# A change to a kernel

A Trainium2 kernel in Tile for eight cores. Each change is traced through the code before it is run; then its result is given, and at the end why.

## The reference

~~~python
import numpy as np
import jax
import jax.numpy as jnp
def _softmax(x, axis=-1):
    return jax.nn.softmax(x, axis=axis)
def _gelu(x):
    return jax.nn.gelu(x, approximate=True)
def _silu(x):
    return jax.nn.silu(x)
def _sigmoid(x):
    return jax.nn.sigmoid(x)
def _layernorm(x, axis=-1, eps=1e-05):
    m = jnp.mean(x, axis=axis, keepdims=True)
    v = jnp.var(x, axis=axis, keepdims=True)
    return (x - m) / jnp.sqrt(v + eps)
def _scatter_add(tgt, idx, src, axis=0):
    return tgt.at[idx].add(src)
def _segment_sum(src, seg, n):
    return jax.ops.segment_sum(src, seg, n)
kernel_name = 'mk_rec_standalone_d1_rec_r8_cd14e1'
def setup_float32(seed: int=0):
    np.random.seed(seed)
    _w = jnp.asarray
    def _rec_inputs():
        import jax
        import jax.numpy as jnp
        _rk = jax.random.key(0)
        r_F = -7.10856e-05 + 0.999911 * jax.random.normal(jax.random.fold_in(_rk, 1), (2048, 64, 128), jnp.float32)
        return r_F
    r_F = _rec_inputs()
    def _L0_rec_setup():
        import jax, jax.numpy as jnp
        import numpy as np
        B, NF, D = (1024, 64, 128)
        key = jax.random.key(0)
        k1, k2, k3, k4 = jax.random.split(key, 4)
        F = jax.random.normal(k1, (B, NF, D), dtype=jnp.float32)
        W = jax.random.normal(k2, (NF, NF, D), dtype=jnp.float32) * 0.05
        K_w = jax.random.normal(k3, (D, D), dtype=jnp.float32) * (1.0 / np.sqrt(D))
        Q_w = jax.random.normal(k4, (D, D), dtype=jnp.float32) * (1.0 / np.sqrt(D))
        return {'F': F, 'W': W, 'K_w': K_w, 'Q_w': Q_w}
    _L0_rec_all = _L0_rec_setup()
    _L0_rec_in = {k: v for k, v in _L0_rec_all.items() if k in ('W', 'K_w', 'Q_w')}
    del _L0_rec_all
    return {'r_F': r_F, 'L0_rec_W': _L0_rec_in['W'], 'L0_rec_K_w': _L0_rec_in['K_w'], 'L0_rec_Q_w': _L0_rec_in['Q_w']}
def reference_float32(r_F, L0_rec_W, L0_rec_K_w, L0_rec_Q_w):
    import jax
    import jax.numpy as jnp
    def _L0_rec_ref(F, W, K_w, Q_w):
        import jax, jax.numpy as jnp
        import numpy as np
        B, NF, D = (1024, 64, 128)
        Kf = jnp.einsum('bjd,ed->bje', F, K_w)
        S = jnp.einsum('bid,bjd->bij', F, Kf)
        out = jnp.einsum('bij,ijd->bid', S, W)
        out = out + jnp.einsum('bid,ed->bie', F, Q_w)
        return out
    y = _L0_rec_ref(r_F, L0_rec_W, L0_rec_K_w, L0_rec_Q_w)
    return y
_drawn_inputs = setup_float32
def setup_float32(seed=0):
    import zlib
    import numpy as np
    out = dict(_drawn_inputs(seed))
    spreads = {}
    factors = {}
    for name, (base, spread) in spreads.items():
        noise = np.random.default_rng([zlib.crc32(name.encode()), seed]).standard_normal(out[name].shape)
        drawn = base * np.exp(spread * noise) if base else spread * noise
        out[name] = jnp.asarray(drawn.astype(out[name].dtype))
    for name, factor in factors.items():
        out[name] = (out[name] * factor).astype(out[name].dtype)
    return out
def setup_inputs():
    return {k: jnp.asarray(v).astype(jnp.bfloat16) for k, v in setup_float32(0).items()}
def reference(**inputs):
    out = reference_float32(**{k: v.astype(jnp.float32) for k, v in inputs.items()})
    return jax.tree.map(lambda v: v.astype(jnp.bfloat16), out)
~~~

## The kernel

This version passes the check below.

~~~python
import contextlib
import numpy as np
from concourse import mybir
import concourse.bass as bass
from concourse.kernels.custom_comms.operand import get_peer_info
from concourse.libnrt import PhysicalAddress
from concourse.replica_groups import logical_to_physical_core_id
from concourse.masks import make_identity
BF = mybir.dt.bfloat16
F32 = mybir.dt.float32
ET = mybir.EngineType
NF, D = 64, 128
ROUNDS = [16] + [32] * 8 + [16]
NE = 3
NR = len(ROUNDS)
EARLY = sum(ROUNDS[:NE])
RU = 4
FBUFS = 2
FIRST = [(0, 0, 0), (0, 0, 1), (0, 2, 0), (0, 0, 4), (0, 1, 1), (0, 1, 4), (0, 2, 1),
         (0, 3, 0), (0, 2, 4), (0, 3, 1), (0, 3, 4), (1, 0, 0),
         (1, 0, 1), (1, 2, 0), (1, 0, 4), (1, 1, 1), (1, 1, 4), (1, 2, 1), (2, 0, 0), (1, 2, 4)]
UNITS = [(r, slice(t, t + 8)) for r, nb in enumerate(ROUNDS) for t in range(0, nb // 2, 8)]
ORDER = [0, 1, 4, 5, 2, 3, 6, 7]
def place(arm):
    return ORDER.index(arm.logical % 8)
def places(r):
    return range(8) if r < NE else sorted(ORDER.index(q) for q in range(1, 5)) if r == NR - 1 else range(1, 8)
def groups(u):
    return [(1, 4), (4, 8)] if u < 9 else [(1, 8)]
def pieces(u):
    t = UNITS[u][1].start
    cuts = {0: [0, 2, 4, 6, 8], 1: [0, 2, 4, 8], 3: [0, 8]}.get(u, [0, 4, 8] if u < 6 else [0, 8])
    return [slice(t + a, t + b) for a, b in zip(cuts, cuts[1:])]
def input_shard_spec():
    return {}
def diag(ap, step, n):
    l = [list(x) for x in ap.ap]
    return bass.AP(ap.tensor, ap.offset, l[:2] + [[step, n]] + l[2:])
def rank_pa(arm, rank):
    logical = arm.logical - arm.logical % 8 + rank
    phys = logical_to_physical_core_id(logical, arm.node_id_4)
    return PhysicalAddress.from_phys(phys, node_id=arm.node_id_4)
def batch0(q, r):
    n = ROUNDS[r]
    if r < NE:
        return 8 * sum(ROUNDS[:r]) + q * n
    if r == NR - 1:
        return 8 * EARLY + (ORDER[q] - 1) * n
    return 8 * EARLY + 4 * ROUNDS[-1] + 7 * sum(ROUNDS[NE:r]) + ((q if r == NE else ORDER[q]) - 1) * n
def rows(x, b0, nb):
    return x[b0:b0 + nb].rearrange("b (h t) d -> (b h) t d", t=nb // 2)
def kernel(tc, ins, outs):
    nc = tc.nc
    F, W, Kw, Qw = ins["r_F"], ins["L0_rec_W"], ins["L0_rec_K_w"], ins["L0_rec_Q_w"]
    out = outs[0]
    with contextlib.ExitStack() as es:
        E = es.enter_context
        const = E(tc.sbuf_pool(name="const", bufs=1))
        opool = E(tc.sbuf_pool(name="opool", bufs=1))
        work = E(tc.sbuf_pool(name="work", bufs=1))
        loads = E(tc.sbuf_pool(name="loads", bufs=1))
        rpool = E(tc.sbuf_pool(name="rpool", bufs=1))
        psum = E(tc.psum_pool(name="psum", bufs=1))
        osb = [opool.tile([128, nb // 2, D], BF, name=f"o{r}") for r, nb in enumerate(ROUNDS)]
        recv = [rpool.tile([128, 7, 8, D], BF, name=f"recv{k}") for k in range(RU)]
        wt = [const.tile([128, 16, D], BF, name=f"wt{k}") for k in range(2)]
        wsh = [const.tile([128, 2, D], BF, name=f"wsh{k}") for k in range(2)]
        ksb = const.tile([128, D], BF, name="ksb")
        qsb = const.tile([128, D], BF, name="qsb")
        qT = const.tile([128, D], BF, name="qT")
        ident = const.tile([128, 128], BF, name="ident")
        warm = const.tile([128, 512], BF, name="warm")
        scr = const.tile([128, 8], BF, name="scr")
        fts = {}
        def f_tile(r):
            T = ROUNDS[r] // 2
            bufs = 1 if T == 8 else FBUFS
            fts[r] = loads.tile([128, T, D], BF, name=f"f{T}", tag=f"f{T}", bufs=bufs)
        for r in range(NE + 1):
            f_tile(r)
        pid = nc.scalar.partition_id()
        lsem = [tc.alloc_semaphore(f"ld{k}") for k in range(2)]
        def load_f(r):
            f_tile(r)
            n = ROUNDS[r]
            with tc.tile_critical(name=f"load{r}", done={(lsem[r % 2], 16): [fts[r]]}):
                nc.scalar.dma_start(
                    out=fts[r][:], in_=rows(F[bass.ds(pid * n + batch0(0, r), n)], 0, n),
                    cond=(pid != 0), cond_hint=True).then_inc(lsem[r % 2], 16)
        E(tc.manual_schedule())
        NU = len(UNITS)
        NC = NU - RU
        NP = sum(len(groups(u)) * len(pieces(u)) for u in range(RU))
        cc = E(tc.collective(replica_groups=[list(range(8))], shared_outs=[x[:] for x in recv] + [x[:] for x in wt],
                             sems=NP + RU + 3, alternate_barrier_sems=True))
        it = iter(cc.sems)
        rs = [[[next(it) for _ in groups(u)] for _ in pieces(u)] for u in range(RU)]
        for u in range(RU, NU):
            rs.append([p[-len(groups(u)):] for p in rs[u - RU][-len(pieces(u)):]])
        cs = [next(it) for _ in range(RU)]
        wsem = [next(it) for _ in range(2)]
        done = next(it)
        nc.gpsimd.dma_start(out=ksb[:], in_=Kw[:, :])
        make_identity(nc, ident[:])
        nc.vector.memset(warm[:], 0.0)
        nc.gpsimd.dma_start(out=qsb[:], in_=Qw[:, :])
        nc.scalar.copy(scr[:], warm[:, 0:8])
        st = {nb: [const.tile([128, 32, 128], BF, name=f"st{nb}_{k}") for k in range(nb // 16)] for nb in (16, 32)}
        nc.vector.memset(st[16][0][:], 0.0)
        nc.gpsimd.memset(st[32][0][:], 0.0)
        def after(x, y):
            tc.add_manual_dep(x.ins, y.ins.name, mybir.DependencyInfo(
                mybir.DependencyClass.Sync, mybir.DependencyReason.DATA))
        for arm in tc.SwitchCoreId([ET.SP], n=128):
            me = arm.logical % 8
            f0, f1 = (rows(F, batch0(place(arm), r), ROUNDS[r]) for r in range(2))
            for h in range(2):
                nc.sync.dma_start(out=fts[0][:, h * 4:h * 4 + 4], in_=f0[:, h * 4:h * 4 + 4])
            for k in range(2):
                for h in range(2):
                    i0 = h * 32 + (me // 2) * 8 + k * 4 + (me % 2) * 2
                    last_shard = nc.sync.dma_start(out=wsh[k][h * 64:h * 64 + 64],
                                                   in_=W[i0:i0 + 2].rearrange("i j d -> j i d"))
                nc.sync.dma_start(out=fts[1][:, k * 8:k * 8 + 8], in_=f1[:, k * 8:k * 8 + 8])
        for k in range(2):
            inc = cc.remote_dma_broadcast_einops(wt[k][:].rearrange("p (r u) d -> p r (u d)", r=8),
                                                 wsh[k][:].rearrange("p u d -> p (u d)"),
                                                 remote_sem=wsem[k], repeat="R p f -> S p R f", local_sem=done)
            cc.wait_inc(wsem[k], inc, acquire=[wt[k][:]])
        nc.gpsimd.memset(st[32][1][:], 0.0)
        def evac(e, o, i):
            return nc.vector.tensor_copy(o, i) if e == 0 else nc.scalar.copy(o, i)
        pw = psum.tile([128, 512], F32, name="pw", tag="o1")
        def filler(n):
            for _ in range(n):
                nc.tensor.matmul(pw[:, 0:128], warm[:, 0:128], warm[:, 0:128], start=True, stop=True)
        ctx, left = {}, {}
        def begin(r):
            nb = ROUNDS[r]
            c = dict(nb=nb, T=nb // 2, nih=128 // nb, A=64 // nb, g={})
            c["ft"] = work.tile([128, nb, 64], BF, name="ft", tag="ft", bufs=3)
            c["ftc"] = c["ft"][:].rearrange("d b i -> d (b i)")
            c["ftf"] = c["ft"][:].rearrange("d b (h t) -> d (b h) t", t=c["T"])
            c["S"] = st[nb][r % len(st[nb])]
            ctx[r] = c
        def TR(r, k, tag=None):
            c = ctx[r]
            if r == 0:
                for h in range(2):
                    p = psum.tile([128, 4, 128], BF, name="pft", tag=f"{('ft', 's')[h]}{k}")
                    for t in range(2):
                        nc.tensor.transpose(p[:, t, :], fts[r][:, k * 4 + h * 2 + t, :], ident[:])
                    t0 = k * 4 + h * 2
                    evac(h, c["ftf"][:, :, t0:t0 + 2].rearrange("d p t -> d t p"), p[:, 0:2])
                return
            p = psum.tile([128, 4, 128], BF, name="pft", tag=tag or f"ft{k % 2}")
            for t in range(4):
                nc.tensor.transpose(p[:, t, :], fts[r][:, k * 4 + t, :], ident[:])
            evac(k % 2, c["ftf"][:, :, k * 4:k * 4 + 4].rearrange("d p t -> d t p"), p[:])
        def G(r, ch, tag=None):
            c = ctx[r]
            c["g"][ch] = g = work.tile([128, 512], BF, name="g", tag=f"g{ch % 2}", bufs=2)
            n = 256 if r == 0 else 512
            for h in range(512 // n):
                pg = psum.tile([128, n], F32, name="pg", tag=f"{('g', 'ft')[ch]}{h}" if r == 0 else tag or f"g{ch % 2}")
                b = ch * 512 + h * n
                nc.tensor.matmul(pg[:], ksb[:], c["ftc"][:, b:b + n], start=True, stop=True)
                evac(ch % 2 if r else h, g[:, h * n:(h + 1) * n], pg[:])
        def SS(r, ch, tag=None):
            c = ctx[r]
            A, T, nih, e, g = c["A"], c["T"], c["nih"], ch % 2, c["g"][ch]
            ps = psum.tile([128, 4, 128], F32, name="ps", tag=tag or f"s{e}")
            for q in range(4):
                b = ch * 512 + q * 128
                nc.tensor.matmul(ps[:, q, :], c["ftc"][:, b:b + 128], g[:, q * 128:q * 128 + 128],
                                 start=(q == 0), stop=(q == 3))
            n = T // (2 if r == 0 else 1)
            for t0 in range(0, T, n):
                for bp in range(2):
                    for ihp in range(2):
                        hs = slice(ihp * 64, ihp * 64 + 64)
                        c0 = bp * 64 + ihp * 32
                        src = ps[bp * 64:bp * 64 + 64, :, c0:c0 + 32].rearrange(
                            "p q (a t) -> p q a t", a=A)[:, :, :, t0:t0 + n]
                        b0 = ch * 8 + bp
                        base = c["S"][hs, t0 * A:(t0 + n) * A:A].rearrange("p t (b h) -> p h b t", h=nih)[
                            :, ihp * A, b0:ch * 8 + 8:2]
                        evac(e, diag(base, 128 + 1, A), src)
        def O(r, k, hs=None):
            c = ctx[r]
            A, T, S = c["A"], c["T"], c["S"]
            n = 2 if r == 0 or (r, k) == (1, 0) else 4
            for h in hs or range(4 // n):
                po = psum.tile([128, n, 128], F32, name="po", tag=f"o{(k + h + (n == 2 and r)) % 2}")
                t0 = k * 4 + h * n
                for t in range(n):
                    nc.tensor.matmul(po[:, t, :], c["ftf"][:, :, t0 + t], qT[:], start=(t == 0), stop=False)
                for t in range(n):
                    for a in range(A):
                        x = a * T + t0 + t
                        nc.tensor.matmul(po[:, t, :], S[:, (t0 + t) * A + a, :],
                                         wt[(x >> 2) & 1][:, (x >> 3) * 4 + (x & 3), :],
                                         start=False, stop=(t == n - 1 and a == A - 1))
                left[r, k, h] = evac(1 if (r, k) == (0, 1) else (k + h) % 2, osb[r][:, t0:t0 + n, :], po[:])
        def C(r):
            return ROUNDS[r] // 8
        def run(items):
            for x in items:
                x[0](*x[1:])
        def load(r):
            if NE < r < NR:
                load_f(r)
        def load_next(r):
            for arm in tc.SwitchCoreId([ET.SP], n=128):
                me = place(arm)
                if me in places(r):
                    src = rows(F, batch0(me, r), ROUNDS[r])
                    n = 8 if me else 16
                    for t in range(0, 16, n):
                        ld = nc.sync.dma_start(out=fts[r][:, t:t + n], in_=src[:, t:t + n])
                        after(ld, left[r - 2, t // 8, 0] if me else last_shard)
        def q_transpose():
            pq = psum.tile([128, 128], BF, name="pq", tag="g0")
            nc.tensor.transpose(pq[:], qsb[:], ident[:])
            nc.scalar.copy(qT[:], pq[:])
        run([(filler, 18), (begin, 0), (TR, 0, 0), (TR, 0, 1), (filler, 6),
             (G, 0, 0), (G, 0, 1), (SS, 0, 0), (q_transpose,), (SS, 0, 1),
             (filler, 2), (begin, 1), (TR, 1, 0), (TR, 1, 1), (O, 0, 0),
             (TR, 1, 2, "g0"), (TR, 1, 3, "g1"), (O, 0, 1, [0]), (load_next, 2),
             (G, 1, 0, "ft0"), (G, 1, 1, "ft1"), (G, 1, 2), (G, 1, 3),
             (SS, 1, 0), (SS, 1, 1), (O, 0, 1, [1]), (SS, 1, 2, "ft0"), (SS, 1, 3, "ft1"),
             (begin, 2), (TR, 2, 0, "g0"), (TR, 2, 1, "g1"), (O, 1, 0), (TR, 2, 2), (TR, 2, 3), (O, 1, 1), (load_next, 3),
             (G, 2, 0), (G, 2, 1), (O, 1, 2), (SS, 2, 0), (SS, 2, 1), (G, 2, 2), (G, 2, 3), (O, 1, 3),
             (SS, 2, 2), (SS, 2, 3), (load, 4), (begin, 3), (TR, 3, 0), (TR, 3, 1), (O, 2, 0), (TR, 3, 2), (TR, 3, 3),
             (O, 2, 1), (G, 3, 0), (G, 3, 1), (begin, 4), (O, 2, 2), (SS, 3, 0), (SS, 3, 1), (G, 3, 2), (G, 3, 3),
             (TR, 4, 0), (TR, 4, 1), (O, 2, 3), (SS, 3, 2), (SS, 3, 3), (TR, 4, 2), (TR, 4, 3), (load, 5)])
        def has(f, r, k):
            if r < NR and k < C(r):
                f(r, k)
        for r in range(3, NR):
            if r + 2 < NR:
                begin(r + 2)
            O(r, 0)
            has(G, r + 1, 0), has(G, r + 1, 1)
            O(r, 1)
            has(O, r, 2)
            has(SS, r + 1, 0), has(SS, r + 1, 1)
            has(O, r, 3)
            has(G, r + 1, 2), has(G, r + 1, 3)
            has(TR, r + 2, 0), has(TR, r + 2, 1)
            has(SS, r + 1, 2), has(SS, r + 1, 3)
            has(TR, r + 2, 2), has(TR, r + 2, 3)
            load(r + 3)
        SP = nc.sync
        def store(r, q0, q1, buf, ts):
            nb, T, n = ROUNDS[r], ROUNDS[r] // 2, q1 - q0
            b0 = batch0(q0, r)
            dst = out[b0:b0 + n * nb].rearrange("(q b) (h t) d -> q (b h) t d", q=n, t=T)
            dst = dst.rearrange("q p t d -> p q t d")[:, :, ts]
            SP.dma_start(out=dst.rearrange("p q t d -> p q (t d)"), in_=buf.rearrange("p q t d -> p q (t d)"))
        for arm in tc.SwitchCoreId([ET.Pool, ET.SP], n=128):
            me = place(arm)
            if me == 0:
                peers = {q: (rank_pa(arm, ORDER[q]), get_peer_info(arm.pa, rank_pa(arm, ORDER[q])).peer_dma_mask)
                         for q in range(1, 8)}
                inc = [0] + [bin(get_peer_info(pa, arm.pa).peer_dma_mask).count("1") for pa, _ in peers.values()]
                cc.wait_entry_barrier(synchronizes=[x[:] for x in recv])
                def arrive(u):
                    r, ts = UNITS[u]
                    for k, p in enumerate(pieces(u)):
                        for (q0, q1), sem in zip(groups(u), rs[u][k]):
                            cc.wait_inc(sem, sum(inc[q] for q in range(q0, q1) if q in places(r)), acquire=[
                                recv[u % RU][:, q0 - 1:q1 - 1, p.start - ts.start:p.stop - ts.start]])
                acks = 0
                for u in range(RU):
                    arrive(u)
                todo = {}
                for u, (r, ts) in enumerate(UNITS):
                    for k, p in enumerate(pieces(u)):
                        for q0, q1 in ([(0, 1)] if r < NE else []) + groups(u):
                            todo[u, k, q0] = (q1, p)
                for u in range(2):
                    todo[u, 0, 0] = (1, slice(0, todo.pop((u, 1, 0))[1].stop))
                order = FIRST + [x for x in todo if x not in FIRST]
                for n, (u, k, q0) in enumerate(order):
                    r, ts = UNITS[u]
                    buf = recv[u % RU]
                    q1, p = todo[u, k, q0]
                    step = max(1, 8 // (p.stop - p.start))
                    for q in range(q0, q1, step):
                        if q not in places(r):
                            continue
                        e = min(q + step, q1)
                        src = buf[:, q - 1:e - 1, p.start - ts.start:p.stop - ts.start] if q else osb[r][:, p].unsqueeze(1)
                        store(r, q, e, src, p)
                    if u in [x[0] for x in order[n + 1:]]:
                        continue
                    if u < NC:
                        for q in places(UNITS[u + RU][0]):
                            if q:
                                pa, m = peers[q]
                                cc.remote_sem_update(cs[u % RU], pid=pa.pnc, routing_id=pa.rid,
                                                     dma_engine_mask=m & -m, release=[buf[:]], local_sem=done)
                                acks += 1
                        arrive(u + RU)
                cc.wait_inc(done, acks + 2 * nc.gpsimd.remote_dma_broadcast_local_sem_inc, block_collective=True)
            else:
                dst = rank_pa(arm, 0)
                m = get_peer_info(arm.pa, dst).peer_dma_mask
                sent = 0
                for u, (r, ts) in enumerate(UNITS):
                    if me not in places(r):
                        continue
                    if u >= RU:
                        cc.wait_inc(cs[u % RU], 1, block_collective=True)
                    for k, p in enumerate(pieces(u)):
                        sem = rs[u][k][[q0 <= me < q1 for q0, q1 in groups(u)].index(True)]
                        cc.remote_dma(recv[u % RU][:, me - 1, p.start - ts.start:p.stop - ts.start], osb[r][:, p],
                                      remote_sem=sem, pid=dst.pnc, routing_id=dst.rid, dma_engine_mask=m, local_sem=done)
                        sent += bin(m).count("1")
                cc.wait_inc(done, sent + 2 * nc.gpsimd.remote_dma_broadcast_local_sem_inc, block_collective=True)
~~~

## The check

Each version is built for the chip and then run in the instruction-level simulator with its race detector on. The run must end, and the outputs must be finite and agree with the reference within bounds. A version can fail by a data race, a semaphore race, a deadlock, NaN or inf, wrong values, a read of memory that it has not written, or a refusal by the build. The simulator fills memory that was never written with NaN and refuses most reads of bytes that still belong to an earlier tile. Tile gives a tile its slot at its first write; tiles of one tag take their slots in the order in which the code first writes them, while other ready work may be reordered; a deadlock over slots is found when the kernel is built.

## Change 1, to the kernel above

~~~diff
--- before.py
+++ after.py
@@ -10,21 +10,21 @@
 F32 = mybir.dt.float32
 ET = mybir.EngineType
 NF, D = 64, 128
-ROUNDS = [16] + [32] * 8 + [16]
+ROUNDS = [16] * 2 + [32] * 8
 NE = 3
 NR = len(ROUNDS)
 EARLY = sum(ROUNDS[:NE])
 RU = 4
 FBUFS = 2
-FIRST = [(0, 0, 0), (0, 0, 1), (0, 2, 0), (0, 0, 4), (0, 1, 1), (0, 1, 4), (0, 2, 1),
-         (0, 3, 0), (0, 2, 4), (0, 3, 1), (0, 3, 4), (1, 0, 0),
-         (1, 0, 1), (1, 2, 0), (1, 0, 4), (1, 1, 1), (1, 1, 4), (1, 2, 1), (2, 0, 0), (1, 2, 4)]
+LAST = 6
+FIRST = [(0, 0, 0), (0, 0, 1), (0, 2, 0), (0, 0, 4), (0, 1, 1), (0, 1, 4), (0, 3, 0), (0, 2, 1), (0, 2, 4),
+         (0, 3, 1), (0, 3, 4), (1, 0, 0), (1, 0, 1), (1, 2, 0), (1, 0, 4), (1, 1, 1), (1, 1, 4), (1, 2, 1), (2, 0, 0), (1, 2, 4)]
 UNITS = [(r, slice(t, t + 8)) for r, nb in enumerate(ROUNDS) for t in range(0, nb // 2, 8)]
 ORDER = [0, 1, 4, 5, 2, 3, 6, 7]
 def place(arm):
     return ORDER.index(arm.logical % 8)
 def places(r):
-    return range(8) if r < NE else sorted(ORDER.index(q) for q in range(1, 5)) if r == NR - 1 else range(1, 8)
+    return range(8) if r < NE else sorted(ORDER.index(q) for q in range(1, LAST + 1)) if r == NR - 1 else range(1, 8)
 def groups(u):
     return [(1, 4), (4, 8)] if u < 9 else [(1, 8)]
 def pieces(u):
@@ -46,7 +46,7 @@
         return 8 * sum(ROUNDS[:r]) + q * n
     if r == NR - 1:
         return 8 * EARLY + (ORDER[q] - 1) * n
-    return 8 * EARLY + 4 * ROUNDS[-1] + 7 * sum(ROUNDS[NE:r]) + ((q if r == NE else ORDER[q]) - 1) * n
+    return 8 * EARLY + LAST * ROUNDS[-1] + 7 * sum(ROUNDS[NE:r]) + ((q if r == NE else ORDER[q]) - 1) * n
 def rows(x, b0, nb):
     return x[b0:b0 + nb].rearrange("b (h t) d -> (b h) t d", t=nb // 2)
 def kernel(tc, ins, outs):
@@ -74,8 +74,7 @@
         fts = {}
         def f_tile(r):
             T = ROUNDS[r] // 2
-            bufs = 1 if T == 8 else FBUFS
-            fts[r] = loads.tile([128, T, D], BF, name=f"f{T}", tag=f"f{T}", bufs=bufs)
+            fts[r] = loads.tile([128, T, D], BF, name=f"f{T}", tag=f"f{T}", bufs=FBUFS)
         for r in range(NE + 1):
             f_tile(r)
         pid = nc.scalar.partition_id()
@@ -88,6 +87,8 @@
                     out=fts[r][:], in_=rows(F[bass.ds(pid * n + batch0(0, r), n)], 0, n),
                     cond=(pid != 0), cond_hint=True).then_inc(lsem[r % 2], 16)
         E(tc.manual_schedule())
+        make_identity(nc, ident[:])
+        nc.gpsimd.dma_start(out=ksb[:], in_=Kw[:, :])
         NU = len(UNITS)
         NC = NU - RU
         NP = sum(len(groups(u)) * len(pieces(u)) for u in range(RU))
@@ -100,8 +101,6 @@
         cs = [next(it) for _ in range(RU)]
         wsem = [next(it) for _ in range(2)]
         done = next(it)
-        nc.gpsimd.dma_start(out=ksb[:], in_=Kw[:, :])
-        make_identity(nc, ident[:])
         nc.vector.memset(warm[:], 0.0)
         nc.gpsimd.dma_start(out=qsb[:], in_=Qw[:, :])
         nc.scalar.copy(scr[:], warm[:, 0:8])
@@ -121,7 +120,7 @@
                     i0 = h * 32 + (me // 2) * 8 + k * 4 + (me % 2) * 2
                     last_shard = nc.sync.dma_start(out=wsh[k][h * 64:h * 64 + 64],
                                                    in_=W[i0:i0 + 2].rearrange("i j d -> j i d"))
-                nc.sync.dma_start(out=fts[1][:, k * 8:k * 8 + 8], in_=f1[:, k * 8:k * 8 + 8])
+                nc.sync.dma_start(out=fts[1][:, k * 4:k * 4 + 4], in_=f1[:, k * 4:k * 4 + 4])
         for k in range(2):
             inc = cc.remote_dma_broadcast_einops(wt[k][:].rearrange("p (r u) d -> p r (u d)", r=8),
                                                  wsh[k][:].rearrange("p u d -> p (u d)"),
@@ -225,13 +224,12 @@
             nc.scalar.copy(qT[:], pq[:])
         run([(filler, 18), (begin, 0), (TR, 0, 0), (TR, 0, 1), (filler, 6),
              (G, 0, 0), (G, 0, 1), (SS, 0, 0), (q_transpose,), (SS, 0, 1),
-             (filler, 2), (begin, 1), (TR, 1, 0), (TR, 1, 1), (O, 0, 0),
-             (TR, 1, 2, "g0"), (TR, 1, 3, "g1"), (O, 0, 1, [0]), (load_next, 2),
-             (G, 1, 0, "ft0"), (G, 1, 1, "ft1"), (G, 1, 2), (G, 1, 3),
-             (SS, 1, 0), (SS, 1, 1), (O, 0, 1, [1]), (SS, 1, 2, "ft0"), (SS, 1, 3, "ft1"),
-             (begin, 2), (TR, 2, 0, "g0"), (TR, 2, 1, "g1"), (O, 1, 0), (TR, 2, 2), (TR, 2, 3), (O, 1, 1), (load_next, 3),
-             (G, 2, 0), (G, 2, 1), (O, 1, 2), (SS, 2, 0), (SS, 2, 1), (G, 2, 2), (G, 2, 3), (O, 1, 3),
-             (SS, 2, 2), (SS, 2, 3), (load, 4), (begin, 3), (TR, 3, 0), (TR, 3, 1), (O, 2, 0), (TR, 3, 2), (TR, 3, 3),
+             (filler, 2), (begin, 1), (TR, 1, 0), (TR, 1, 1), (O, 0, 0), (O, 0, 1, [0]), (load_next, 2),
+             (G, 1, 0), (O, 0, 1, [1]), (G, 1, 1), (SS, 1, 0), (SS, 1, 1),
+             (begin, 2), (TR, 2, 0), (TR, 2, 1), (O, 1, 0), (TR, 2, 2), (TR, 2, 3), (O, 1, 1), (load_next, 3),
+             (G, 2, 0), (G, 2, 1), (G, 2, 2, "ft0"), (G, 2, 3, "ft1"),
+             (SS, 2, 0), (SS, 2, 1), (SS, 2, 2, "g0"), (SS, 2, 3, "g1"),
+             (load, 4), (begin, 3), (TR, 3, 0), (TR, 3, 1), (O, 2, 0), (TR, 3, 2), (TR, 3, 3),
              (O, 2, 1), (G, 3, 0), (G, 3, 1), (begin, 4), (O, 2, 2), (SS, 3, 0), (SS, 3, 1), (G, 3, 2), (G, 3, 3),
              (TR, 4, 0), (TR, 4, 1), (O, 2, 3), (SS, 3, 2), (SS, 3, 3), (TR, 4, 2), (TR, 4, 3), (load, 5)])
         def has(f, r, k):
~~~

### Trace

1. Hunks in order.
- `ROUNDS` becomes 16,16,32×8; `FIRST` swaps (0,3,0) and (0,2,1); `LAST = 6` widens `places(9)`.
- `batch0` uses `LAST * ROUNDS[-1]`.
- `f_tile` gives both tags, f8 and f16, `bufs=FBUFS`, that is 2.
- `make_identity` and the `ksb` DMA move ahead of `tc.collective`.
- The `fts[1]` load is cut 4+4 instead of 8+8.
- The run list is rewritten for a two-chunk round 1, with new PSUM tags for G and SS of round 2.

2. Does the batch split cover all 2048 rows? EARLY = 16+16+32 = 64, so 512 rows are early. Round 9 takes 6·32 = 192, and rounds 3 to 8 take 7·192 = 1344. The sum is 2048. `places(9)` is the sorted indices of cores 1..6, {1,4,5,2,3,6}, which is 1..6; `(ORDER[q] - 1) * n` gives 0,96,128,32,64,160. No overlap and no hole.

3. Units: u0 = r0, u1 = r1, u2,u3 = r2, u4,u5 = r3, then pairs up to u16,u17 = r9. NU is 18 as before. NP = 2·(4+3+2+1) = 20. Stores with step 2 occur for u4,u5 in r3, where `q if r == NE` makes places contiguous. From u6 on, pieces are 8 long and step is 1, so the permuted ORDER is harmless.

4. Are FIRST's keys in `todo`? For u0 the pop of (0,1,0) leaves (0,0,0),(0,2,0),(0,3,0). For u1, (1,0,0) and (1,2,0) remain. (2,0,0) exists because r2 < NE. All twenty keys are present. u0 ends at (0,3,4) and u1 at (1,2,4), and the acks follow those.

5. Do semaphore counts agree? The receiver sums `inc[q]` over places(r), and each sender in places(r) sends every piece. At u12, `places(UNITS[16][0])` is 1..6, so six acks go out; core place 7 skips u16 and u17 by `if me not in places(r): continue`. Each waiting sender gets one increment. The counts close.

6. Does sharing `st[16][0]` between r0 and r1 mix S? All O(0,·) are in the list before SS(1,0): `(G, 1, 0), (O, 0, 1, [1]), (G, 1, 1), (SS, 1, 0)`. Both rounds write the same diagonal positions (A=4, T=8), so the memset zeros elsewhere hold, and the WAR dependency is tracked.

7. PSUM tags through the new list: TR(1,0) ft0, TR(1,1) ft1, O(0,0) o0 and o1, O(0,1,[0]) o1, G(1,0) g0, O(0,1,[1]) o0, G(1,1) g1, SS(1,·) s0,s1, TR(2,·) ft0,ft1, O(1,0) o1 then o0, O(1,1) o1, G(2,·) g0,g1,ft0,ft1, SS(2,·) s0,s1,g0,g1. Each tile is evacuated by its own function before the next of its tag is written. Eight tags, one bank each. SBUF `g` has two slots per tag: G(2,2) takes the slot of G(1,0), freed by SS(1,0). No cycle over slots appears.

8. Manual dependencies: `left[r - 2, t // 8, 0]` for load_next(2) needs (0,0,0) and (0,1,0), and both O calls precede it. For load_next(3), O(1,0) and O(1,1) precede it. Keys exist.

9. Moved `make_identity` and `ksb`: their destinations are `const` tiles and the first readers, TR(0) and G(0,0), are far later. Space: f8 grows by 2 KiB, on a total of roughly 155 KiB against about 208 KiB. Nothing there.

10. Who writes each f16 slot, on each core? Before the change f16 held r1, r2, r3, …, with two slots. `fts[1]` was loaded on every core, since that arm has no place test, and r2 was loaded on every core because places(2) is `range(8)`. Both slots were therefore written on core 0 before round 3.

11. Now r0 and r1 use f8, and f16 starts at r2. `load_next(2)` writes one slot on all eight cores. `load_next(3)` has `if me in places(r)`, and places(3) is `range(1, 8)`; place 0 issues no load. `load_f(4)` has `cond=(pid != 0)`, so core 0 skips it, and likewise for rounds 5 to 9. So on core 0 only one of the two f16 slots is ever written.

12. Does core 0 read the other slot? `TR` runs outside any SwitchCoreId, on every core: `nc.tensor.transpose(p[:, t, :], fts[r][:, k * 4 + t, :], ident[:])`. TR(3,0) reads `fts[3]`. With r2 in the first slot, r3 takes the second, which was never written on core 0.

13. Could the allocator return r2's slot to r3, since TR(2,3) comes before load_next(3) in the list? Then r4, whose `(load, 4)` comes before `(TR, 3, 0)`, would have to take the other slot while r3 is live, and TR(4,0) on core 0 reads it. Either assignment ends in core 0 transposing 4 KiB per partition that nothing wrote. No memset of `loads` is printed.

14. Does the bad data reach an output? Core 0 stores its own osb only for r < NE, and its PSUM and `st[32]` contents from round 3 on do not leave the core. So the values in DRAM would be right; on core 0 the read itself is at fault, and the NaN fill would then run through the transpose. The check can count a read of unwritten memory as a failure regardless of use.

15. The other f8 slot: r0 and r1 are both loaded on all cores, and r9 no longer uses f8. Round 9 on core 7 loads rows 512+192 onward, in bounds and unsent. load_f(9) shares `lsem[1]` with load 7, and takes the f16 slot TR(7) has released, so the increments stay ordered.

16. Weighing: batches, semaphores, tags and S sharing close. The one fault is that moving round 1 out of tag f16 removes the write that initialised its second slot on core 0, while rounds 3 onward still transpose from it there. It occurs on every schedule. The forecast is a read of never-written SBUF at core 0's TR(3,0), or TR(4,0) under the other slot choice. The same event might be reported as a NaN on the way; the unwritten read comes first.

Verdict before the run: it reads memory that it has not written, or goes out of bounds (chance of passing: 10 in 100).

### Result

The version produced NaN or inf.

~~~text
concourse.bass_interp.WorkerFailure: Worker process crashed during simulation: 1 (exit code 1)
Worker 1 raised bass_rust.NonfiniteError: pft_1960 has 65536 nan elements, 100%
~~~

## Trying a fix

Step 12 of the trace found it: the message's `pft_1960`, 65536 elements or 128·4·128, all NaN, fits a `TR` tile transposed wholly from the unwritten `f16` slot. That "Worker 1" is core 0 is likely, not printed. Place 0 must fill `fts[3]` too.

~~~diff
--- before.py
+++ after.py
@@ -213,10 +213,9 @@
             for arm in tc.SwitchCoreId([ET.SP], n=128):
                 me = place(arm)
-                if me in places(r):
-                    src = rows(F, batch0(me, r), ROUNDS[r])
-                    n = 8 if me else 16
-                    for t in range(0, 16, n):
-                        ld = nc.sync.dma_start(out=fts[r][:, t:t + n], in_=src[:, t:t + n])
-                        after(ld, left[r - 2, t // 8, 0] if me else last_shard)
+                src = rows(F, batch0(me, r), ROUNDS[r])
+                n = 8 if me else 16
+                for t in range(0, 16, n):
+                    ld = nc.sync.dma_start(out=fts[r][:, t:t + n], in_=src[:, t:t + n])
+                    after(ld, left[r - 2, t // 8, 0] if me else last_shard)
         def q_transpose():
             pq = psum.tile([128, 128], BF, name="pq", tag="g0")
~~~

Place 0 now loads `fts[3]` from batch 512 + 192 - 32 = 672, which lies inside F, so both `f16` slots hold finite data before the skipped loads reuse them. The rows are never stored by core 0. No tile or semaphore is added, and the dependency on `last_shard` is the one round 2 already uses. The remaining risk is a fault that the NaN hid, or a worker number that really means another core. Chance of passing: 82 in 100.

The patched version passed the check.

The run confirms that filling round 3's `f16` tile on core 0 removes the NaN; since it changes the loads of place 0 alone, the NaN arose on core 0, though no printed line says how the workers are numbered. The patched version was not run on a chip. The patch only quiets the check: core 0 still computes unused results, now after an extra SP load. "Place 0 must fill `fts[3]` too" is too strong: skipping the later rounds' compute there would also do. "The rows are never stored by core 0" is false of output rows 672 to 703, which it stores from core 6's data in `recv`.

## Why change 1 failed

The deciding rule is the checker's: unwritten memory is filled with NaN, and non-finite values raise. In the passing kernel rounds 1 and 2 were loaded on all eight cores and wrote both `f16` slots, so core 0's later rounds transposed old finite bytes.

On a chip only the checker objects: core 0 stores its own `osb` only for `r < NE` and sends nothing from it, and `S` for round 2 is consumed before round 4 rewrites `st[32][0]`.

The trace in hindsight. The forecast was right about the cause, not about the kind of report. Steps 10 to 12 decided it.

Step 16 is false where it says "the unwritten read comes first": the simulator let the read pass and raised `NonfiniteError` on a transpose's result. Step 14 had described that NaN running through the transpose.

Step 13 left open which tile gets the unwritten slot; the message does not name the round. The patched version passes with the same tags, batch split and counts, which supports steps 2, 5 and 7. It also adds no tile, so the space total of step 9 stands.

To carry over. When a change moves a tile to another tag, check for each core which writes had initialised the old tag's slots, and whether a core that skips its loads still reads them; here such a read shows up as NaN in the first result.
